# A change to a kernel

A Trainium2 kernel in raw Bass. Each change is traced through the code before it is run; then its result is given, and at the end why.

## The inputs

The reference program's inputs, by name, type and shape:

~~~text
x: float32 [16, 56, 128]
ctx_1024: float32 [16, 1500, 128]
mask_Bx1xSxS2_if1: int32 [16, 1, 56, 1500]
g_xattn: float32 [2]
g_ffn: float32 [2]
L0_xattn_Wv: float32 [8, 8]
L0_xattn_Wk: float32 [8, 8]
L0_xattn_Wq: float32 [8, 8]
L0_xattn_Wo: float32 [128, 128]
L0_xattn_bo: float32 [128]
L0_ffn_gate_w: float32 [128, 8]
L0_ffn_sh_gate: float32 [128, 256]
L0_ffn_sh_up: float32 [128, 256]
L0_ffn_sh_down: float32 [256, 128]
L0_ffn_rt_gate: float32 [8, 128, 256]
L0_ffn_rt_up: float32 [8, 128, 256]
L0_ffn_rt_down: float32 [8, 256, 128]
L1_xattn_Wq: float32 [1024, 128]
L1_xattn_bq: float32 [1024]
L1_xattn_Wkv: float32 [2048, 128]
L1_xattn_bkv: float32 [2048]
L1_xattn_Wo: float32 [128, 1024]
L1_xattn_bo: float32 [128]
L1_ffn_w_gate: float32 [512, 128]
L1_ffn_w_up: float32 [512, 128]
L1_ffn_w_down: float32 [128, 512]
~~~

## The kernel

This version passes the check below. Parts that the changes do not touch are left out, as marked.

~~~python
import concourse.bass as bass
from concourse import mybir
from contextlib import ExitStack
import math
import struct
F32 = mybir.dt.float32
F16 = mybir.dt.float16
BF16 = mybir.dt.bfloat16
I32 = mybir.dt.int32
ALU = mybir.AluOpType
ACT = mybir.ActivationFunctionType
AX = mybir.AxisListType
def wait(engine, semaphore, value):
    if not isinstance(value, int) or value > 0:
        engine.wait_ge(semaphore, value)
def flamingo_kernel(nc, x, ctx_in, mask, g_xattn, g_ffn,
                    wv0, wk0, wq0, wo0, bo0, gate_w, sh_gate, sh_up, sh_down, rt_gate, rt_up, rt_down,
                    wq1, bq1, wkv1, bkv1, wo1, bo1, w_gate, w_up, w_down, out):
    B, S, E = x.shape
    S2 = ctx_in.shape[1]
    H = 16
    D0 = E // H
    D1 = wq1.shape[0] // H
    KC = 12
    KP = S2 // KC
    ROWS = H * S
    NTOK = B * S
    TT = NTOK // 128
    HALF = NTOK // 2
    G = 4
    HG = H // G
    GC = HG * S
    T0 = 8
    R0 = 2 * S
    HALF_ROWS = ROWS // 2
# ... lines 36 to 42 stand in the diff
    INNER0 = sh_gate.shape[1]
    IC = INNER0 // 128
# ... lines 45 to 51 stand in the diff
    W_SCALE = 2.0 ** 8
    ROUND = 1.5 * 2.0 ** 23
    LAST = B // 2 - 1
    EARLY = (B - 2) * S // 128
    ctx = ExitStack()
    with ctx:
        def sb(name, shape, dt=F32):
            return ctx.enter_context(nc.sbuf_tensor(name, shape, dt))
        sems = {}
        def sem(name):
            if name not in sems:
                sems[name] = ctx.enter_context(nc.semaphore(name))
            return sems[name]
        ident = sb("ident", [128, 128])
        ident16 = sb("ident16", [128, 128], F16)
# ... lines 67 to 74 stand in the diff
        expert_id = sb("expert_id", [128, NE])
        expert_row = sb("expert_row", [NE, NE, 128], F16)
# ... lines 77 to 82 left out
        block_t = sb("block_t", [128, NTOK])
# ... lines 84 to 87 left out
        gate_w_sb = sb("gate_w_sb", [128, NE])
        g_w = sb("g_w", [128, NE + 1, INNER0])
        u_w = sb("u_w", [128, NE + 1, INNER0])
# ... lines 91 to 115 left out
        e_row = [sb(f"e_row{p}", [128, S2]) for p in range(2)]
        neg_max = sb("neg_max", [128, T0])
        row_sum = sb("row_sum", [128, T0])
# ... lines 119 to 126 stand in the diff
            size = 1
            for n in shape[1:]:
                size *= n
            words = size if dt in (F32, I32) else (size + 1) // 2
            t = region[0:shape[0], at[0]:at[0] + words]
            at[0] += words
            assert at[0] <= REGION, at[0]
            if dt is not F32:
                t = t.bitcast(dt)
            if len(shape) > 2:
# ... lines 137 to 145 stand in the diff
        c_sum = [carve([KP, 8, 32]) for _ in range(2)]
        any_row = [carve([KP, S]) for _ in range(2)]
        u_raw = [carve([128, R0]) for _ in range(2)]
        inv_b = carve([128, R0])
# ... lines 150 to 170 stand in the diff
        wo0_sb = carve([128, E])
        wo0_t = carve([128, E])
        assert at[0] <= after_p0
        at[0] = 0
# ... lines 175 to 185 left out
        at[0] = 0
# ... lines 187 to 199 left out
        at[0] = before_p1
# ... lines 201 to 216 left out
        at[0] = 0
        xq = carve([128, TT, E], BF16)
        xq_t = carve([128, TT, 128], BF16)
        hq = carve([128, 2, INNER1], BF16)
# ... lines 221 to 227 stand in the diff
        bank = ctx.enter_context(nc.psum_tensor("bank", [128, 8, 512], F32))
        U_BANK = 7
        T_BANK = 6
        def score_banks1(par, t):
            first = 3 * ((t + par) % 2)
            return bank[:, first:first + 3, 0:4 * KP]
        def pair(u):
            return bank[:, 3 + 2 * (u % 2):5 + 2 * (u % 2), :]
        def pair_flat(u, dt=F32):
            t = pair(u).rearrange("p a b -> p (a b)")
            return t if dt is F32 else t.bitcast(dt)
# ... lines 239 to 247 stand in the diff
            k, at_b, at_par = RING0.index(what) - 2, b, par
            while True:
                if k < 0:
# ... lines 251 to 270 stand in the diff
                        pe.wait_ge(sem("block_done0"), at_b - 1)
                else:
                    pe.wait_ge(sem("neg_row0"), at_b * 2 + (n + 2))
                    if n == 1:
                        pe.wait_ge(sem("any_row0"), at_b + 2)
                return
        def wait_apart(engine, name, *waits):
            for semaphore, count in waits:
                wait(engine, semaphore, count)
            engine.sem_inc(sem(f"passed_{name}"), 1)
        def batches(engine, body):
            body(0, 0, True, False)
            body(1, 1, False, False)
            with engine.Fori(1, LAST) as i:
                body(i * 2, 0, False, False)
                body(i * 2 + 1, 1, False, False)
            body(B - 2, 0, False, False)
            body(B - 1, 1, False, True)
        def per_use(b, par, n):
            if isinstance(b, int):
                return ((b - par) // 2 + 1) * n
            return (b - par) * (n // 2) + n
# ... lines 293 to 306 left out
        def load(engine, name, pairs):
            for dst, src in pairs:
                few = src.shape[-1] * src.shape[0] <= 1024 or len(src.shape) == 2 and src.shape[1] <= 8
                engine.dma_start(dst, src, allow_slow_non_contiguous=few).then_inc(sem(name), 16)
        def sync_load_context(sp, b, par):
            wait_apart(sp, "sp", (sem("low0"), b - 1))
            wait_apart(sp, "sp", (sem("c_sum0"), b - 1))
# ... lines 314 to 329 stand in the diff
        def sync_turned_out(sp, b):
            wait_apart(sp, "sp", (sem("ct_done0_1"), b + 1))
            sp.dma_start(turned_rows[b], c_t0).then_inc(sem("turned_out0"), 16)
        def sync_turned_in(sp, b, par, n):
            if n == 0:
                wait_apart(sp, "sp", (sem("scores1"), (b - 1) * T1))
# ... lines 336 to 338 left out
                wait_apart(sp, "sp", (sem("pv_done1"), 4 * (b - 1)))
# ... lines 340 to 343 left out
        def sync_turn1(sp, b, par, t):
            grp = 0 if t < GROUPS1[1][0] else 1
            first = GROUPS1[grp][0]
            if t == first:
                wait_apart(sp, "sp", (sem("pv_done1"), 4 * (b - 1) + 2 * grp + 2))
            wait_apart(sp, "sp", (sem("low_done1"), b * T1 + t + 1))
# ... lines 350 to 354 left out
            wait_apart(sp, "sp", (sem("inverse_row1"), 2 * b + grp + 1))
# ... lines 356 to 359 left out
            wait_apart(sp, "sp", (sem("inverse_out1"), (2 * b + grp + 1) * 16))
            wait_apart(sp, "sp", (sem("u_scaled1"), 2 * b + grp))
# ... lines 362 to 365 left out
        def _(sp):
            load(sp, "in_x", [(x_tok[:], x.rearrange("b s e -> (b s) e").rearrange("(t p) e -> p t e", p=128))])
            for n, w in enumerate((wq0, wk0, wv0)):
                sp.dma_start(w8[:, n, :], w.unsqueeze(0).broadcast_to((H, D0, D0))).then_inc(sem("in_w8"), 16)
            load(sp, "in_w0", [(wo0_sb[:], wo0), (bo0_col[:], bo0.rearrange("(e o) -> e o", o=1))])
# ... lines 371 to 378 stand in the diff
                    kv = wkv1.rearrange("(k two part d) e -> two part d k e", two=2, part=2, d=D1)
# ... lines 380 to 406 stand in the diff
                    load(sp, "in_bv", [(bv1_col[64 * two:64 * two + 64], bkv[two, 1])])
                load(sp, "in_wf", [(wg_sb[:, 0], w_gate.rearrange("(j p) h -> p j h", p=128)),
# ... lines 409 to 424 stand in the diff
            for third in range(2):
# ... lines 426 to 460 left out
        @block.gpsimd
# ... lines 462 to 487 stand in the diff
            pool.memset(c_split0[:], 0.0).then_inc(sem("pad0"), 1)
# ... lines 489 to 495 stand in the diff
                pool.memset(c_sum[p][:], 0.0).then_inc(sem("pv_zero"), 1)
            pool.wait_ge(sem("pv_zero"), 4)
            for p in range(2):
                pool.memset(c_pv[p][:, :, :, 0:1], 1.0).then_inc(sem("pv_const"), 1)
                pool.memset(c_sum[p][:, :, 0:1], float(KC)).then_inc(sem("pv_const"), 1)
            def split0(b, par):
                wait_apart(pool, "pool", (sem(f"ctx_in0_{par}"), per_use(b, par, 16)), (sem("ct_turned0"), 2 * b),
                           (sem("split_out0"), 16 * b))
                source = c_in[par][:].rearrange("p c (g d) -> p c g d", g=G)
                high, low = c_split0[0:KP, :, 0], c_split0[0:KP, :, 1]
                pool.tensor_copy(high, source).then_inc(sem("high0"), 1)
# ... lines 507 to 516 stand in the diff
                pool.tensor_copy(c_pv[par][:, :, :, 1:17], c_in[par][:].rearrange("p c (j d) -> p c j d", d=16))\
                    .then_inc(sem("c_pv0"), 1)
            def context_sum0(b, par):
                pool.tensor_tensor(sum_6[:], c_in[par][:, 0:6, :], c_in[par][:, 6:12, :], ALU.add).then_inc(sem("sum_step0"), 1)
                pool.wait_ge(sem("sum_step0"), b * 3 + 1)
                pool.tensor_tensor(sum_3[:], sum_6[:, 0:3, :], sum_6[:, 3:6, :], ALU.add).then_inc(sem("sum_step0"), 1)
                pool.wait_ge(sem("sum_step0"), b * 3 + 2)
                pool.tensor_tensor(sum_1[:], sum_3[:, 0, :], sum_3[:, 1, :], ALU.add).then_inc(sem("sum_step0"), 1)
                pool.wait_ge(sem("sum_step0"), b * 3 + 3)
                pool.tensor_tensor(c_sum[par][:, :, 1:17], sum_1[:].rearrange("p (j d) -> p j d", d=16),
                                   sum_3[:, 2, :].rearrange("p (j d) -> p j d", d=16), ALU.add).then_inc(sem("c_sum0"), 1)
            def divide0(b, par, h):
                pool.wait_ge(sem("inv0"), b * 2 + (h + 1))
                if par == 0 and h == 0 and not (isinstance(b, int) and b < 2):
                    pool.wait_ge(sem("projected0"), b)
                pool.tensor_tensor(u0[:, par, h, :], u_raw[h][:], inv_b[:], ALU.mult).then_inc(sem("u_done0"), 1)
            split0(0, 0)
            mask0(0, 0)
# ... lines 535 to 557 stand in the diff
            def low_weights(third):
# ... lines 559 to 590 left out
            wait(pe, sem("const"), 1)
# ... lines 592 to 594 left out
        def pe_block_turn(pe, ready, tiles, where, name="block_ready"):
            pe.wait_ge(sem(name), ready)
            for t in tiles:
                pe.transpose(where(t), block_t[:, 128 * t:128 * (t + 1)], ident[:]).then_inc(sem("block_turned"), 1)
        def pe_norm_half(pe, tiles):
            pe.wait_ge(sem("ln_norm"), TT * 2 + tiles[-1] + 1)
# ... lines 601 to 613 stand in the diff
                last = pe.matmul(place[:, 0, R0 * t:R0 * (t + 1)], negc[:, t:t + 1].broadcast_to((R0, 128)), ident16[0:R0, 0:R0],
# ... lines 615 to 619 left out
        def pe_st0(pe, b, par, h, i):
# ... lines 621 to 636 stand in the diff
                wait(pe, sem("u_raw0"), b * 2 + h)
                pe.wait_ge(sem("c_sum0"), b + 1)
                pe.wait_ge(sem("any_row0"), b + 1)
            pe.wait_ge(sem("exp0"), b * (2 * NP) + (NP * h + i + 1))
# ... lines 641 to 659 left out
            last.then_inc(sem("projected0"), 2)
        def pe_prep0(pe, b, n, place):
            pe.wait_ge(sem("low0"), b + 1)
            if isinstance(b, int) and b == 0 and n == 0:
                pe.wait_ge(sem("const"), 3)
            into = place.rearrange("p a b -> p (a b)").bitcast(F16)
            for c in range(KC):
                last = pe.transpose(into[:, 128 * c:128 * (c + 1)],
                                    c_split0[:, c, n].rearrange("p g d -> p (g d)"), ident16[:])
            last.then_inc(sem("ct_turned0"), 1)
# ... lines 670 to 673 left out
        def pe_turn1(pe, b, par, t, u, after_proj=False):
# ... lines 675 to 728 left out
        def _(pe):
# ... lines 730 to 733 left out
# ... lines 734 to 765 stand in the diff
                    after = (b, par, 1) if h == 0 else (b + 1, 1 - par, 0)
                    has_before, has_after = h == 1 or not first, h == 0 or not last
                    for i in range(NP):
                        if has_before:
                            pe_pv0(pe, *before, i)
# ... lines 771 to 779 stand in the diff
                            if h == 0 and par == 1 and not (isinstance(b, int) and b < 3):
                                pe_proj0(pe, b - 1, ring0("spread", h))
# ... lines 782 to 790 stand in the diff
# ... lines 791 to 793 left out
            wait_ring0(pe, B, 0, "spread", 0)
# ... lines 795 to 806 left out
            def heads4(two, k, n, lhs, rhs, name):
                rows = slice(64 * two, 64 * two + 64)
# ... lines 809 to 822 left out
            pe.wait_ge(sem("in_ffn0"), 16 * 5)
# ... lines 824 to 1017 left out
            act.wait_ge(sem("st0"), b * (2 * NP) + (NP * h + i + 1))
# ... lines 1019 to 1027 left out
            act.wait_ge(sem("projected0"), b)
# ... lines 1029 to 1040 left out
        def act_high1(act, b, par, t, u):
            grp = 0 if t < GROUPS1[1][0] else 1
            at = t - GROUPS1[grp][0]
# ... lines 1044 to 1048 left out
        def act_inverse1(act, b, grp):
            act.wait_ge(sem("inverse_turned1"), 2 * b + grp + 1)
            wait(act, sem("inverse_out1"), (2 * b + grp) * 16)
            a, z = GROUPS1[grp]
            act.copy(inverse_row[0:z - a], inverse_turned()[0:z - a]).then_inc(sem("inverse_row1"), 1)
        def act_context0(act, b, par, n, place):
# ... lines 1055 to 1062 stand in the diff
        def _(act):
            def load_table(function):
                act.activation(warm[:], ones_f[:, 0:1], function).then_inc(sem("warm"), 1)
# ... lines 1066 to 1071 left out
            act.copy(wo0_t[:], bank[:, 3, 0:E]).then_inc(sem("w0_sb"), 1)
# ... lines 1073 to 1080 stand in the diff
            load_table(ACT.Exp)
            def layer0(b, par, first, last):
                for h in range(2):
                    for i in range(NP):
# ... lines 1085 to 1094 stand in the diff
                part = slice(3 * third, 3 * third + 3)
                for w, split in ((g_w, g_split), (u_w, u_split)):
                    act.copy(split[:, part, 0, :], w[:, part, :]).then_inc(sem("gu_high"), 1)
            act.wait_ge(sem("gu_scaled"), 2)
            act.wait_ge(sem("st0"), B * 2 * NP)
# ... lines 1100 to 1254 left out
        def dve_norm(dve, number, tiles):
            dve.wait_ge(sem("ln_rstd"), number + 1)
            for t in tiles:
                dve.tensor_scalar(x_norm[:, t, :], x_tok[:, t, :], mean_var[:, t, 0:1], rstd[:, t:t + 1],
                                  ALU.subtract, ALU.mult).then_inc(sem("ln_norm"), 1)
        def dve_residual(dve, turned, gate, tiles, where):
            dve.wait_ge(sem("block_turned"), turned)
            for t in tiles:
# ... lines 1263 to 1284 stand in the diff
                dve.tensor_copy(any_row[par][:], place[0:KP, 1, 0:S]).then_inc(sem("any_row0"), 1)
# ... lines 1286 to 1314 left out
        def dve_low1(dve, b, par, t):
# ... lines 1316 to 1319 left out
            half = halves1[(t + par) % 2]
            dve.tensor_tensor(half[:, 1, :, 0:KP], e_row[(t + par) % 2][:].rearrange("p (c k) -> p c k", c=KC),
                              half[:, 0, :, 0:KP], ALU.subtract).then_inc(sem("low_done1"), 1)
# ... lines 1323 to 1350 stand in the diff
                                block_diag[:, 2, :].rearrange("p (a j o d) -> p a j o d", a=2, j=4, o=2)[:, a, :, odd, :])\
                    .then_inc(sem("w0_place"), 1)
# ... lines 1353 to 1364 stand in the diff
            dve_max0(dve, 0, 0, 4)
            def layer0(b, par, first, last):
                for h in range(2):
                    after = (b, par, 1) if h == 0 else (b + 1, 1 - par, 0)
                    has_after = h == 0 or not last
                    if has_after:
                        dve_max0(dve, after[0], after[1], 4 * after[2] + 1)
                    if not first:
                        dve_inv0(dve, b - 1, h, ring0("spread", h))
                    if has_after:
                        for t in (2, 3):
                            dve_max0(dve, after[0], after[1], 4 * after[2] + t)
                        dve_neg0(dve, *after, ring0("neg", h))
                    if not last:
                        dve_max0(dve, b + 1, 1 - par, 4 * h)
# ... lines 1380 to 1474 left out
            for n in range(2 * H):
                h, half = n % H, n // H
# ... lines 1477 to 1485 left out
            for half in halves1:
# ... lines 1487 to 1493 stand in the diff
                    nxt = (b, par, t + 1) if t < T1 - 1 else (b + 1, 1 - par, 0)
# ... lines 1495 to 1509 left out
            def quantise(call, a, z):
                dve.wait_ge(sem("ln_norm"), 3 * TT + z)
                done = 9 * call
                amax, scale, x = x_amax[:, a:z], x_qscale[:, a:z], x_norm[:, a:z]
# ... lines 1514 to 1586 left out
~~~

## The check

Each version is built for the chip and then run in the instruction-level simulator with its race detector on. The run must end, and the outputs must be finite and agree with the reference within bounds. A version can fail by a data race, a semaphore race, a deadlock, NaN or inf, wrong values, a read of memory that it has not written, or a refusal by the build. The simulator fills memory that was never written with NaN and refuses most reads of bytes that still belong to an earlier tile.

## Change 1, to the kernel above

~~~diff
--- before.py
+++ after.py
@@ -36,7 +36,10 @@
     NP = KC // 2
     FOLD = 64.0
     FOLD_MAX = 60000.0
-    MASKED = 1e19
+    MASKED = 1e9
+    MASK_ROW = 60000.0
+    HP = H // 2
+    KS = 33 + 2 * D0 + S
     T1 = ROWS // 128
     UC = KC // 2
     NE = gate_w.shape[1]
@@ -45,7 +48,6 @@
     INNER1 = w_gate.shape[0]
     JC = INNER1 // 128
     EPS = 1e-5
-    NEG = -1e20
     SCALE0 = float(E) ** -0.5
     SCALE1 = float(D1) ** -0.5
     LIFT = 14.0 * math.log(2.0)
@@ -67,8 +69,8 @@
         ones_f = sb("ones_f", [128, 128])
         half_neg = sb("half_neg", [128, TT])
         head_of = sb("head_of", [128, H])
-        place = sb("place", [128, HG, 32])
-        row_of = sb("row_of", [R0, H // 2, S], BF16)
+        inverse_row = sb("inverse_row", [4, 128])
+        row_of = sb("row_of", [S, HP, S], F16)
         negc = sb("negc", [R0, 4], F16)
         unfold = sb("unfold", [128, 4])
         none_valid = sb("none_valid", [R0, 1], F16)
@@ -119,8 +121,9 @@
         row_inv = sb("row_inv", [128, 2, T1])
         neg_shift = sb("neg_shift", [128, T1])
         lift = sb("lift", [128, 1])
-        masked = e_row[0][0:R0, :]
-        REGION = 35072
+        mask_in = e_row[1][0:S].bitcast(I32)
+        bank_max = sb("bank_max", [128, T0, 3])
+        REGION = 35080
         region = sb("region", [128, REGION])
         at = [0]
         def carve(shape, dt=F32):
@@ -137,9 +140,9 @@
                 dims = [f"d{n}" for n in range(len(shape) - 1)]
                 t = t.rearrange(f"p ({' '.join(dims)}) -> p {' '.join(dims)}", **dict(zip(dims, shape[1:])))
             return t
-        q0_flat = carve([97, B * ROWS + 128 - R0], F16)
+        q0_flat = carve([KS, B * ROWS + 128 - R0], F16)
         q0 = q0_flat[:, 0:B * ROWS].rearrange("q (b r) -> q b r", b=B)
-        c_stack = [carve([97, G, KC, 128], F16) for _ in range(2)]
+        c_stack = [carve([KS, HP, KC, 128], F16) for _ in range(2)]
         hole_at = at[0]
         u0 = carve([128, 2, 2, R0])
         out0_w = carve([128, 4, 128])
@@ -150,21 +153,19 @@
         sum_3 = carve([KP, 3, E])
         sum_1 = carve([KP, E])
         split_at = B * ROWS + H * 128
-        assert at[0] <= split_at
-        at[0] = split_at
-        c_split0 = carve([128, KC, 2, G, 32], F16)
-        c_t0 = carve([128, 2, KC, 128], F16)
-        mask_in = carve([R0, S2], I32)
-        mask_flat = [carve([R0, S2 + 4], BF16) for _ in range(2)]
-        mask_bias = [m[:, 0:S2].rearrange("q (c k) -> q c k", c=KC) for m in mask_flat]
+        c_split0, c_t0 = (w[:].rearrange("p e i -> p (e i)")[:, 0:KC * 128].bitcast(F16) for w in (g_w, u_w))
+        c_split0 = c_split0.rearrange("p (c n g d) -> p c n g d", c=KC, n=2, g=G)
+        c_t0 = c_t0.rearrange("p (n c k) -> p n c k", n=2, c=KC)
         before_p0 = at[0]
         p0 = carve([KP, KC, HALF_ROWS])
         after_p0 = at[0]
         c_pv = [carve([KP, KC, 8, 32]) for _ in range(2)]
         sum_6 = carve([KP, 6, E])
         spread_w = carve([128, 4, 32])
+        mask_rows = [carve([S, KC, 128], F16), e_row[0][0:S].bitcast(F16)[:, 0:KC * 128]
+                     .rearrange("p (c k) -> p c k", c=KC)]
         at[0] = before_p0
-        a_heads = carve([128, H, 3, 32])
+        a_heads = carve([128, HP, 2, 64])
         v_heads = carve([128, 4, 128])
         w8 = carve([128, 3, D0])
         block_diag = carve([128, 3, E])
@@ -221,7 +222,6 @@
         hq_t = carve([128, 2, JC, 128], BF16)
         silu1 = carve([128, 2, INNER1])
         act1 = carve([128, 2, INNER1])
-        inverse_row = place[0:4].rearrange("p g d -> p (g d)")
         split_rows = nc.dram_tensor("split_rows", [B, KP, KC, 2, E], F16, kind="Internal").ap()
         turned_rows = nc.dram_tensor("turned_rows", [B, 128, 2, KC, 128], F16, kind="Internal").ap()
         inverse_rows = nc.dram_tensor("inverse_rows", [2, ROWS], F32, kind="Internal").ap()
@@ -239,9 +239,9 @@
         def pair_chunks(u, cols):
             return pair_flat(u)[0:KP, 0:UC * 128].rearrange("p (c n) -> p c n", n=128)[:, :, 0:cols]
         block = ctx.enter_context(nc.Block())
-        RING0 = [("s", 0, 0), ("prep", 0), ("s", 0, 1), ("spread", 0), ("s", 0, 2), ("prep", 1), ("s", 0, 3), ("s", 0, 4),
-                 ("s", 0, 5), ("neg", 0), ("s", 1, 0), ("s", 1, 1), ("spread", 1), ("s", 1, 2), ("s", 1, 3), ("s", 1, 4),
-                 ("s", 1, 5), ("neg", 1)]
+        RING0 = [("s", 0, 0), ("s", 0, 1), ("spread", 0), ("s", 0, 2), ("s", 0, 3), ("s", 0, 4), ("s", 0, 5), ("neg", 0),
+                 ("s", 1, 0), ("s", 1, 1), ("prep", 0), ("spread", 1), ("s", 1, 2), ("s", 1, 3), ("prep", 1),
+                 ("s", 1, 4), ("s", 1, 5), ("neg", 1)]
         def ring0(*what):
             return pair(RING0.index(what))
         def wait_ring0(pe, b, par, *what):
@@ -251,20 +251,17 @@
                     k, at_b, at_par = k + len(RING0), b - 1, 1 - par
                 fixed = isinstance(at_b, int)
                 if fixed and at_b < 0:
-                    if k % 2 == 0:
-                        pe.wait_ge(sem("any_row0"), 1)
-                    else:
-                        pe.wait_ge(sem("ct_done0_1"), 1)
+                    pe.wait_ge(sem(f"ct_done0_{k % 2}"), 2)
                     return
                 kind, n = RING0[k][:2]
-                if fixed and (kind == "spread" and at_b == 0 or kind == "prep" and at_b >= B - 1
+                if fixed and (kind == "spread" and at_b == 0 or kind == "prep" and at_b >= B - 2 or kind == "s" and at_b == B
                               or kind == "neg" and n == 1 and at_b == B - 1):
                     k -= 2
                     continue
                 if kind == "s":
                     pe.wait_ge(sem("exp0"), at_b * (2 * NP) + (NP * n + RING0[k][2] + 1))
                 elif kind == "prep":
-                    pe.wait_ge(sem(f"ct_done0_{n}"), at_b + 2)
+                    pe.wait_ge(sem(f"ct_done0_{n}"), at_b + 3)
                 elif kind == "spread":
                     pe.wait_ge(sem("inv0"), at_b * 2 + (n - 1))
                     if n == 0 and at_par == 1 and not (fixed and at_b < 3):
@@ -314,16 +311,19 @@
             sp.dma_start(c_in[par][:], ctx_in[b].rearrange("(p c) e -> p c e", c=KC)).then_inc(sem(f"ctx_in0_{par}"), 16)
         def sync_load_mask(sp, b):
             wait_apart(sp, "sp", (sem("mask_done"), b))
-            for two in range(2):
-                sp.dma_start(mask_in[two * S:(two + 1) * S, :], mask[b, 0]).then_inc(sem("mask_in"), 16)
+            sp.dma_start(mask_in, mask[b, 0]).then_inc(sem("mask_in"), 16)
         def sync_stack(sp, b, par):
             wait_apart(sp, "sp", (sem("st0"), (b - 1) * (2 * NP)))
-            for n in range(2):
-                wait_apart(sp, "sp", (sem(f"ct_done0_{n}"), b + 1))
-                for g in range(G):
-                    for at in ((0, 64), (32,))[n]:
-                        sp.dma_start(c_stack[par][at:at + 32, g], c_t0[32 * g:32 * g + 32, n])\
-                            .then_inc(sem(f"stack{par}_{g}"), 16)
+            wait_apart(sp, "sp", (sem("turned_out0"), 16 * (b + 1)))
+            wait_apart(sp, "sp", (sem("mask_done"), b + 1))
+            for half in range(2):
+                pairs = slice(4 * half, 4 * half + 4)
+                turned = turned_rows[b].rearrange("(g p) n c k -> p n g (c k)", p=2 * D0)
+                for at, n in ((0, 0), (2 * D0, 1), (33, 0)):
+                    sp.dma_start(c_stack[par][at:at + 2 * D0, pairs].rearrange("p g c k -> p g (c k)"), turned[:, n, pairs])\
+                        .then_inc(sem(f"stack{par}_{half}"), 16)
+                sp.dma_start(c_stack[par][KS - S:KS, pairs], mask_rows[par].unsqueeze(1).broadcast_to((S, 4, KC, 128)))\
+                    .then_inc(sem(f"stack{par}_{half}"), 16)
         def sync_split_out(sp, b):
             wait_apart(sp, "sp", (sem("low0"), b + 1))
             sp.dma_start(split_rows[b], c_split0[0:KP].rearrange("p c n g d -> p c n (g d)")).then_inc(sem("split_out0"), 16)
@@ -371,8 +371,32 @@
             sync_load_context(sp, 0, 0)
             sync_load_mask(sp, 0)
             sync_load_context(sp, 1, 1)
+            sp.wait_ge(sem("const_set"), 1)
+            for p in range(2):
+                sp.dma_start(c_stack[p][32:33].rearrange("p g c k -> p g (c k)"),
+                             block_t[0:1, 0:KC * 64].bitcast(F16).unsqueeze(1).broadcast_to((1, HP, KC * 128)))\
+                    .then_inc(sem("stack_const"), 16)
+            sp.wait_ge(sem("const"), 6)
+            sp.dma_start(q0_flat[KS - S:KS, 0:B * ROWS].rearrange("q (n r) -> q n r", r=HALF_ROWS),
+                         row_of[:].rearrange("p h s -> p (h s)").unsqueeze(1).broadcast_to((S, 2 * B, HALF_ROWS)))\
+                .then_inc(sem("stack_const"), 16)
             def layer0(b, par, first, last):
-                if last:
+                ahead = B - b if isinstance(b, int) else B
+                if ahead > 1:
+                    sync_stack(sp, b + 1, 1 - par)
+                if ahead > 3:
+                    sync_load_mask(sp, b + 3)
+                if ahead > 2:
+                    sync_split_out(sp, b + 2)
+                    sync_turned_out(sp, b + 2)
+                if ahead > 3:
+                    sync_load_context(sp, b + 3, 1 - par)
+                if ahead == 2:
+                    sp.wait_ge(sem("split_out0"), 16 * B)
+                    sp.wait_ge(sem("turned_out0"), 16 * B)
+                    load(sp, "in_ffn0", [(gate_w_sb[:], gate_w)])
+                    load_ffn0(g_w, rt_gate, sh_gate)
+                    load_ffn0(u_w, rt_up, sh_up)
                     sp.wait_ge(sem("st0"), (B - 3) * 2 * NP)
                     load(sp, "in_w1", [(wo1_sb[:], wo1.rearrange("e (k p) -> e k p", p=128)),
                                        (wq1_sb[:], wq1.rearrange("(k p) e -> p k e", p=128))])
@@ -380,27 +404,14 @@
                     for two in range(2):
                         load(sp, "in_w1", [(wk1_sb[64 * two:64 * two + 64], kv[two, 0]),
                                            (wv1_sb[64 * two:64 * two + 64], kv[two, 1])])
-                else:
-                    sync_split_out(sp, b + 1)
-                    if not (isinstance(b, int) and b + 2 >= B):
-                        sync_load_context(sp, b + 2, par)
-                    sync_stack(sp, b + 1, 1 - par)
-                    sync_turned_out(sp, b + 1)
-                    if not (isinstance(b, int) and b + 2 >= B):
-                        sync_load_mask(sp, b + 2)
-                    if first:
-                        load(sp, "in_ffn0", [(gate_w_sb[:], gate_w)])
-                        load_ffn0(g_w, rt_gate, sh_gate)
-                    elif isinstance(b, int) and b == 1:
-                        load_ffn0(u_w, rt_up, sh_up)
-                    elif isinstance(b, int):
-                        load_small()
+                if ahead == 1:
+                    load_small()
             def load_ffn0(w, routed, shared):
                 load(sp, "in_ffn0", [(w[:, 0:NE, :], routed.rearrange("e h i -> h e i")), (w[:, NE, :], shared)])
             def load_small():
                 bq = bq1.rearrange("(k two p) -> two p k", two=2, p=D1)
                 bkv = bkv1.rearrange("(k two part d) -> two part d k", two=2, part=2, d=D1)
-                sp.wait_ge(sem("const_0"), 11)
+                sp.wait_ge(sem("const_0"), 10)
                 load(sp, "in_w1", [(bq1_pad[0:64, :, 0], bq[0]), (bq1_pad[64:128, :, 1], bq[1]),
                                    (bo1_col[:], bo1.rearrange("(e o) -> e o", o=1))])
                 for two in range(2):
@@ -409,16 +420,27 @@
                                    (wg_sb[:, 1], w_up.rearrange("(j p) h -> p j h", p=128)),
                                    (wg_sb[:, 2], w_down.rearrange("h (j p) -> h j p", p=128))])
             sync_split_out(sp, 0)
+            sync_turned_out(sp, 0)
             sync_stack(sp, 0, 0)
-            sync_turned_out(sp, 0)
             sync_load_mask(sp, 1)
-            batches(sp, layer0)
+            sync_split_out(sp, 1)
+            sync_load_context(sp, 2, 0)
+            sync_load_mask(sp, 2)
+            sync_turned_out(sp, 1)
+            layer0(0, 0, True, False)
+            layer0(1, 1, False, False)
+            with sp.Fori(1, LAST - 1) as i:
+                layer0(i * 2, 0, False, False)
+                layer0(i * 2 + 1, 1, False, False)
+            for b in range(B - 4, B):
+                layer0(b, b % 2, False, b == B - 1)
             sp.wait_ge(sem("split_out0"), 16 * B)
             sp.wait_ge(sem("turned_out0"), 16 * B)
             sp.wait_ge(sem("st0"), B * 2 * NP)
             load(sp, "in_down0", [
                 (d_w[:, 0:NE].rearrange("p e c h -> p (e c) h"), rt_down.rearrange("e (c p) h -> p (e c) h", p=128)),
                 (d_w[:, NE], sh_down.rearrange("(c p) h -> p c h", p=128))])
+            sp.wait_ge(sem("projected0"), B)
             for n in range(2):
                 sync_turned_in(sp, 0, 0, n)
             sp.wait_ge(sem("w_tern"), 3)
@@ -462,26 +484,22 @@
         def _(pool):
             for m in (bq1_pad, ident, ident16, ident_b, expert_row, spread_w, row_of):
                 pool.memset(m[:], 0.0).then_inc(sem("const_0"), 1)
-            for m in (ones_f, head_of, place):
+            for m in (ones_f, head_of):
                 pool.memset(m[:], 1.0).then_inc(sem("const_0"), 1)
             pool.memset(half_neg[:], -0.5).then_inc(sem("const_0"), 1)
-            pool.wait_ge(sem("const_0"), 11)
+            pool.wait_ge(sem("const_0"), 10)
             for m in (ident, ident16, ident_b):
                 pool.affine_select(out=m[:], in_=m[:], compare_op=ALU.not_equal, fill=1.0, base=0,
                                    pattern=[[-1, 128]], channel_multiplier=1).then_inc(sem("const"), 1)
             pool.affine_select(out=head_of[:], in_=head_of[:], compare_op=ALU.is_ge, fill=0.0, base=0,
                                pattern=[[-D0, H]], channel_multiplier=1).then_inc(sem("const"), 1)
-            pool.affine_select(out=place[:], in_=place[:], compare_op=ALU.is_ge, fill=0.0, base=0,
-                               pattern=[[-D0, HG], [1, 32]], channel_multiplier=0).then_inc(sem("const"), 1)
             pool.affine_select(out=spread_w[:], in_=spread_w[:], compare_op=ALU.not_equal, fill=1.0, base=0,
                                pattern=[[-32, 4], [0, 32]], channel_multiplier=1).then_inc(sem("const"), 1)
-            pool.affine_select(out=row_of[:], in_=row_of[:], compare_op=ALU.not_equal, fill=1.0, base=0,
-                               pattern=[[0, H // 2], [-1, S]], channel_multiplier=1).then_inc(sem("const"), 1)
-            pool.wait_ge(sem("const"), 7)
+            pool.affine_select(out=row_of[:], in_=row_of[:], compare_op=ALU.not_equal, fill=MASK_ROW, base=0,
+                               pattern=[[0, HP], [-1, S]], channel_multiplier=1).then_inc(sem("const"), 1)
+            pool.wait_ge(sem("const"), 6)
             pool.affine_select(out=head_of[:], in_=head_of[:], compare_op=ALU.is_ge, fill=0.0, base=D0 - 1,
                                pattern=[[D0, H]], channel_multiplier=-1).then_inc(sem("const"), 1)
-            pool.affine_select(out=place[:], in_=place[:], compare_op=ALU.is_ge, fill=0.0, base=D0 - 1,
-                               pattern=[[D0, HG], [-1, 32]], channel_multiplier=0).then_inc(sem("const"), 1)
             pool.affine_select(out=expert_row[:], in_=expert_row[:], compare_op=ALU.not_equal, fill=1.0, base=0,
                                pattern=[[-1, NE], [0, 128]], channel_multiplier=1).then_inc(sem("const"), 1)
             pool_rstd(pool, 0, 0, (0, TT))
@@ -489,7 +507,7 @@
             for e in range(NE):
                 pool.memset(expert_id[:, e:e + 1], float(e - NE)).then_inc(sem("const"), 1)
             for p in range(2):
-                pool.memset(mask_flat[p][:, S2:S2 + 4], 0.0).then_inc(sem("pad0"), 1)
+                pool.memset(mask_rows[p], 0.0).then_inc(sem("pad0"), 1)
             pool.wait_ge(sem("pad0"), 3)
             for p in range(2):
                 pool.memset(c_pv[p][:], 0.0).then_inc(sem("pv_zero"), 1)
@@ -507,10 +525,12 @@
                 pool.wait_ge(sem("high0"), b + 1)
                 pool.tensor_tensor(low, source, high, ALU.subtract).then_inc(sem("low0"), 1)
             def mask0(b, par):
-                wait_apart(pool, "pool", (sem("mask_in"), (b + 1) * 32), (sem("max_done0"), (b - 1) * T0),
-                           (sem("st0"), (b - 1) * (2 * NP)))
-                pool.tensor_scalar(mask_bias[par][:], mask_in[:].rearrange("q (p c) -> q c p", c=KC),
-                                   0.0, NEG, ALU.is_equal, ALU.mult).then_inc(sem("mask_done"), 1)
+                wait_apart(pool, "pool", (sem("mask_in"), 16 * (b + 1)))
+                if not (isinstance(b, int) and b < 2):
+                    for half in range(2):
+                        wait_apart(pool, "pool", (sem(f"stack{par}_{half}"), per_use(b - 2, par, 64)))
+                pool.tensor_scalar(mask_rows[par][:, :, 0:KP], mask_in.rearrange("q (p c) -> q c p", c=KC),
+                                   0.0, -MASK_ROW, ALU.is_equal, ALU.mult).then_inc(sem("mask_done"), 1)
             def context_pv0(b, par):
                 wait_apart(pool, "pool", (sem(f"ctx_in0_{par}"), per_use(b, par, 16)), (sem("pv_done0"), 2 * (b - 1)),
                            (sem("pv_const"), 4))
@@ -535,23 +555,22 @@
             split0(1, 1)
             context_pv0(0, 0)
             context_sum0(0, 0)
+            mask0(1, 1)
             def layer0(b, par, first, last):
-                if not last:
-                    mask0(b + 1, 1 - par)
+                if not (isinstance(b, int) and b + 2 >= B):
+                    mask0(b + 2, par)
+                    split0(b + 2, par)
                 if not first:
                     divide0(b - 1, 1 - par, 0)
-                if not (isinstance(b, int) and b + 2 >= B):
-                    split0(b + 2, par)
                 if not last:
                     context_pv0(b + 1, 1 - par)
+                    context_sum0(b + 1, 1 - par)
                 if not first:
                     divide0(b - 1, 1 - par, 1)
-                if not last:
-                    context_sum0(b + 1, 1 - par)
-                if isinstance(b, int) and b >= B - 2:
+                if last:
                     pool.wait_ge(sem("in_ffn0"), 16 * 5)
-                    w = (g_w, u_w)[b - (B - 2)]
-                    pool.tensor_scalar(w[:], w[:], W_SCALE, None, ALU.mult).then_inc(sem("gu_scaled"), 1)
+                    for w in (g_w, u_w):
+                        pool.tensor_scalar(w[:], w[:], W_SCALE, None, ALU.mult).then_inc(sem("gu_scaled"), 1)
             batches(pool, layer0)
             divide0(B - 1, 1, 0)
             divide0(B - 1, 1, 1)
@@ -601,13 +620,12 @@
             for t in tiles:
                 pe.transpose(in_bank_7(t), x_norm[:, t, :], ident[:]).then_inc(sem("ln_turned"), 1)
         def pe_rows0(pe, b, par, t):
-            if t % 2 == 0:
-                pe.wait_ge(sem(f"stack{par}_{t // 2}"), per_use(b, par, 48))
-            wait(pe, sem("max_done0"), b * T0 + t)
+            if t % 4 == 0:
+                pe.wait_ge(sem(f"stack{par}_{t // 4}"), per_use(b, par, 64))
             for k in range(3):
-                last = pe.matmul(bank[:, k, 0:4 * KP], q0_flat[0:96, bass.ds(b * ROWS + R0 * t, 128)],
-                                 c_stack[par][0:96, t // 2, 4 * k:4 * k + 4, 0:KP], start=True, stop=True)
-            last.then_inc(sem("scores0"), 1)
+                wait(pe, sem("bank_max0"), 3 * (b * T0 + t - 1) + k + 1)
+                pe.matmul(bank[:, k, 0:4 * KP], q0_flat[0:KS, bass.ds(b * ROWS + R0 * t, 128)],
+                          c_stack[par][0:KS, t, 4 * k:4 * k + 4, 0:KP], start=True, stop=True).then_inc(sem("scores0"), 1)
         def pe_neg0(pe, b, par, h, place):
             pe.wait_ge(sem("negc0"), b * 2 + (h + 1))
             for t in range(4):
@@ -621,16 +639,12 @@
             wait_ring0(pe, b, par, "s", h, i)
             if i == 0:
                 pe.wait_ge(sem("neg_row0"), b * 2 + (h + 1))
-                pe.wait_ge(sem("mask_done"), b + 1)
             for n in range(2):
                 c = 2 * i + n
-                into = ring0("s", h, i)[:, n, :]
-                pe.matmul(into[:, 0:HALF_ROWS], mask_flat[par][:, KP * c:KP * c + 128], row_of[:].rearrange("p h s -> p (h s)"),
-                          start=True, stop=False)
-                for g in range(2):
-                    rows = HALF_ROWS * h + GC * g
-                    last = pe.matmul(into[:, GC * g:GC * (g + 1)], c_stack[par][0:97, 2 * h + g, c, :],
-                                     q0[0:97, b, rows:rows + GC], start=False, stop=(g == 1))
+                for g in range(4):
+                    rows = HALF_ROWS * h + R0 * g
+                    last = pe.matmul(ring0("s", h, i)[:, n, R0 * g:R0 * (g + 1)], c_stack[par][0:KS, 4 * h + g, c, :],
+                                     q0[0:KS, b, rows:rows + R0], start=True, stop=True)
             last.then_inc(sem("st0"), 1)
         def pe_pv0(pe, b, par, h, i):
             if i == 0:
@@ -734,32 +748,37 @@
             pe.wait_ge(sem("in_w0"), 32)
             pe.transpose(bank[:, 3, 0:E], wo0_sb[:], ident[:]).then_inc(sem("w0_made"), 1)
             pe.wait_ge(sem("ln_t"), 2)
-            pe.wait_ge(sem("w0_place"), G)
+            pe.wait_ge(sem("w0_place"), 6)
             for n in range(2 * H):
                 h, half = n // 2, n % 2
                 if n >= 3:
                     pe.wait_ge(sem("q0_low"), n - 2)
-                pe.matmul(bank[0:96, n % 3, 0:HALF], a_heads[:, h].rearrange("p a b -> p (a b)"),
+                pe.matmul(bank[0:64, n % 3, 0:HALF], a_heads[:, h // 2, h % 2],
                           x_norm_t[:, HALF * half:HALF * (half + 1)], start=True, stop=True)\
                     .then_inc(sem("q0_made"), 1)
                 if n == 8:
-                    pe.wait_ge(sem("w0_place"), G + 4)
+                    pe.wait_ge(sem("w0_place"), 6 + 4)
                     pe.wait_ge(sem("w0_sb"), 1)
                     for k in range(4):
                         last = pe.matmul(bank[:, 4, 128 * k:128 * (k + 1)], v_heads[:, k, :], wo0_t[:],
                                          start=True, stop=True)
                     last.then_inc(sem("w0_made"), 1)
-                if n == 20:
+                if n == 12:
                     pe.wait_ge(sem("w0_sb"), 2)
                     for k in range(2):
                         pe_prep0(pe, 0, k, pair(k))
             pe.wait_ge(sem("q0_low"), 2 * H)
-            pe.wait_ge(sem("const_set"), 4)
+            pe.wait_ge(sem("const_set"), 3)
+            pe.wait_ge(sem("stack_const"), 48)
             for t in range(4):
                 pe_rows0(pe, 0, 0, t)
             pe.wait_ge(sem("ct_done0_0"), 1)
             pe_neg0(pe, 0, 0, 0, pair(0))
             pe_rows0(pe, 0, 0, 4)
+            pe.wait_ge(sem("any_row0"), 1)
+            pe_prep0(pe, 1, 0, pair(0))
+            pe.wait_ge(sem("ct_done0_1"), 1)
+            pe_prep0(pe, 1, 1, pair(1))
             def layer0(b, par, first, last):
                 for h in range(2):
                     before = (b, par, 0) if h == 1 else (b - 1, 1 - par, 1)
@@ -771,9 +790,9 @@
                         if i in (1, 4) and has_after:
                             pe_rows0(pe, after[0], after[1], 4 * after[2] + (1 if i == 1 else 3))
                         pe_st0(pe, b, par, h, i)
-                        if i == 0 and h == 0 and not last:
-                            wait_ring0(pe, b, par, "prep", 0)
-                            pe_prep0(pe, b + 1, 0, ring0("prep", 0))
+                        if i in (1, 3) and h == 1 and not (isinstance(b, int) and b + 2 >= B):
+                            wait_ring0(pe, b, par, "prep", i // 2)
+                            pe_prep0(pe, b + 2, i // 2, ring0("prep", i // 2))
                         if i == 1 and not first:
                             wait_ring0(pe, b, par, "spread", h)
                             pe_spread0(pe, b - 1, h, ring0("spread", h))
@@ -782,9 +801,6 @@
                         if i == 2:
                             if has_after:
                                 pe_rows0(pe, after[0], after[1], 4 * after[2] + 2)
-                            if h == 0 and not last:
-                                wait_ring0(pe, b, par, "prep", 1)
-                                pe_prep0(pe, b + 1, 1, ring0("prep", 1))
                     if has_after:
                         wait_ring0(pe, b, par, "neg", h)
                         pe_neg0(pe, *after, ring0("neg", h))
@@ -1055,8 +1071,6 @@
             act.wait_ge(sem("ct_turned0"), 2 * b + n + 1)
             if not (isinstance(b, int) and b == 0):
                 act.wait_ge(sem("turned_out0"), 16 * b)
-                for g in range(G):
-                    act.wait_ge(sem(f"stack{1 - par}_{g}"), per_use(b - 1, 1 - par, 48))
             act.copy(c_t0[:, n].rearrange("p c k -> p (c k)"),
                      place.rearrange("p a b -> p (a b)").bitcast(F16)[:, 0:KC * 128]).then_inc(sem(f"ct_done0_{n}"), 1)
         @block.scalar
@@ -1073,8 +1087,8 @@
             for n in range(2 * H):
                 h, half = n // 2, n % 2
                 act.wait_ge(sem("q0_made"), n + 1)
-                act.copy(q0[0:96, 8 * half:8 * half + 8, S * h:S * (h + 1)],
-                         bank[0:96, n % 3, 0:HALF].rearrange("p (b s) -> p b s", s=S)).then_inc(sem("q0_high"), 1)
+                act.copy(q0[0:33 + 2 * D0, 8 * half:8 * half + 8, S * h:S * (h + 1)],
+                         bank[0:33 + 2 * D0, n % 3, 0:HALF].rearrange("p (b s) -> p b s", s=S)).then_inc(sem("q0_high"), 1)
                 if n == 10:
                     act.wait_ge(sem("w0_made"), 3)
                     act.copy(out0_w[:].rearrange("p a e -> p (a e)"), bank[:, 4, :]).then_inc(sem("w0_sb"), 1)
@@ -1085,10 +1099,12 @@
                         if i == NP - 1 and (h == 1 or not first):
                             act_u0(act, *((b, par, 0) if h == 1 else (b - 1, 1 - par, 1)))
                         act_exp0(act, b, par, h, i)
-                        if h == 0 and i in (0, 2) and not last:
-                            act_context0(act, b + 1, 1 - par, i // 2, ring0("prep", i // 2))
+                        if h == 1 and i in (1, 3) and not (isinstance(b, int) and b + 2 >= B):
+                            act_context0(act, b + 2, par, i // 2, ring0("prep", i // 2))
                         if h == 0 and i == 1 and par == 1 and not (isinstance(b, int) and b < 3):
                             act_block0(act, b - 1, ring0("spread", 0))
+            for n in range(2):
+                act_context0(act, 1, 1, n, pair(n))
             batches(act, layer0)
             act_u0(act, B - 1, 1, 1)
             def gu_high(third):
@@ -1263,22 +1279,21 @@
                 dve.scalar_tensor_tensor(x_tok[:, t, :], where(t), tanh_g[:, gate:gate + 1], x_tok[:, t, :],
                                          ALU.mult, ALU.add).then_inc(sem("residual"), 1)
         def dve_max0(dve, b, par, t):
-            if t == 0:
-                dve.wait_ge(sem("mask_done"), b + 1)
-            wait_apart(dve, "dve", (sem("scores0"), b * T0 + t + 1))
-            dve.tensor_tensor_reduce(out=masked.rearrange("p (a k) -> p a k", a=3),
-                                     in0=bank[0:R0, 0:3, 0:4 * KP],
-                                     in1=mask_bias[par][:].rearrange("p (a c) k -> p a (c k)", a=3),
-                                     scale=-1.0, scalar=3.0e38, op0=ALU.add, op1=ALU.min,
-                                     accum_out=neg_max[0:R0, t:t + 1]).then_inc(sem("max_done0"), 1)
+            for k in range(3):
+                dve.wait_ge(sem("scores0"), 3 * (b * T0 + t) + (k + 1))
+                dve.tensor_reduce(bank_max[0:R0, t, k:k + 1], bank[0:R0, k, 0:4 * KP], AX.X, ALU.max)\
+                    .then_inc(sem("bank_max0"), 1)
         def dve_neg0(dve, b, par, h, place):
-            dve.wait_ge(sem("max_done0"), b * T0 + (4 * h + 4))
+            dve.wait_ge(sem("bank_max0"), 3 * (b * T0) + 3 * (4 * h + 4))
+            dve.tensor_reduce(neg_max[0:R0, 4 * h:4 * h + 4], bank_max[0:R0, 4 * h:4 * h + 4, :], AX.X, ALU.max, negate=True)\
+                .then_inc(sem("max_done0"), 1)
+            dve.wait_ge(sem("max_done0"), b * 2 + (h + 1))
             if h == 0:
                 dve.scalar_tensor_tensor(none_valid[:], neg_max[0:R0, 0:1], MASKED, ones_f[0:R0, 0:1], ALU.is_ge, ALU.mult)
             dve.scalar_tensor_tensor(negc[:], neg_max[0:R0, 4 * h:4 * h + 4], FOLD_MAX * FOLD, unfold[0:R0, :], ALU.min, ALU.mult)\
                 .then_inc(sem("negc0"), 1)
             dve.wait_ge(sem("neg_turned0"), b * 2 + (h + 1))
-            dve.tensor_copy(q0[96:97, b, HALF_ROWS * h:HALF_ROWS * (h + 1)], place[96:97, 0, 0:HALF_ROWS])\
+            dve.tensor_copy(q0[32:33, b, HALF_ROWS * h:HALF_ROWS * (h + 1)], place[32:33, 0, 0:HALF_ROWS])\
                 .then_inc(sem("neg_row0"), 1)
             if h == 0:
                 wait(dve, sem("pv_done0"), (b - 1) * 2)
@@ -1323,28 +1338,27 @@
         @block.vector
         def _(dve):
             fold_twice = struct.unpack("<f", struct.pack("<I", 0x54005400))[0]
-            for p in range(2):
-                row = c_stack[p][96:97].rearrange("p g c k -> p (g c k)").bitcast(F32)
-                dve.memset(row, fold_twice).then_inc(sem("const_set"), 1)
+            dve.memset(block_t[0:1, 0:KC * 64], fold_twice).then_inc(sem("const_set"), 1)
             dve.memset(q0_flat[:, B * ROWS:], 0.0).then_inc(sem("const_set"), 1)
             dve.memset(unfold[:], 1.0 / FOLD).then_inc(sem("const_set"), 1)
             dve_stats(dve, 0, range(TT))
             dve.wait_ge(sem("in_w8"), 16 * 3)
-            dve.wait_ge(sem("const"), 10)
+            dve.wait_ge(sem("const"), 8)
+            dve.memset(a_heads[:], 0.0).then_inc(sem("v_const"), 1)
+            dve.memset(v_heads[:], 0.0).then_inc(sem("v_const"), 1)
             for n in range(3):
                 dve.tensor_tensor(block_diag[:, n, :].rearrange("p (h d) -> p h d", d=D0),
                                   w8[:, n, :].unsqueeze(1).broadcast_to((128, H, D0)),
                                   head_of[:].unsqueeze(2).broadcast_to((128, H, D0)), ALU.mult).then_inc(sem("diag"), 1)
             dve_norm(dve, 0, range(TT))
             dve.wait_ge(sem("diag"), 3)
+            dve.wait_ge(sem("v_const"), 2)
             dve.wait_ge(sem("w0_made"), 1)
-            dve.memset(v_heads[:], 0.0).then_inc(sem("v_const"), 1)
-            for g in range(G):
-                shape = (128, HG, 3, 32)
-                dve.tensor_tensor(a_heads[:, HG * g:HG * (g + 1)],
-                                  bank[:, 2, 32 * g:32 * g + 32].unsqueeze(1).unsqueeze(1).broadcast_to(shape),
-                                  place[:].unsqueeze(2).broadcast_to(shape), ALU.mult).then_inc(sem("w0_place"), 1)
-            dve.wait_ge(sem("v_const"), 1)
+            for at in (0, 2 * D0, 33):
+                for o in range(2):
+                    dve.tensor_copy(a_heads[:, :, o, at + D0 * o:at + D0 * (o + 1)],
+                                    bank[:, 2, 0:E].rearrange("p (g o d) -> p g o d", o=2, d=D0)[:, :, o, :])\
+                        .then_inc(sem("w0_place"), 1)
             for n in range(4):
                 a, odd = n // 2, n % 2
                 dve.tensor_copy(v_heads[:, n, :].rearrange("p (j r) -> p j r", r=32)[:, :, 1 + D0 * odd:1 + D0 * (odd + 1)],
@@ -1353,12 +1367,12 @@
             for n in range(2 * H):
                 h, half = n // 2, n % 2
                 dve.wait_ge(sem("q0_high"), n + 1)
-                low = q0[64:96, 8 * half:8 * half + 8, S * h:S * (h + 1)]
-                dve.tensor_tensor(low, bank[64:96, n % 3, 0:HALF].rearrange("p (b s) -> p b s", s=S), low,
+                low = q0[32:33 + 2 * D0, 8 * half:8 * half + 8, S * h:S * (h + 1)]
+                dve.tensor_tensor(low, bank[32:33 + 2 * D0, n % 3, 0:HALF].rearrange("p (b s) -> p b s", s=S), low,
                                   ALU.subtract).then_inc(sem("q0_low"), 1)
-                if n == 20:
+                if n == 12:
                     dve_context(dve, (0, 1))
-            dve.wait_ge(sem("const_set"), 4)
+            dve.wait_ge(sem("const_set"), 3)
             for t in range(4):
                 dve_max0(dve, 0, 0, t)
             dve_neg0(dve, 0, 0, 0, pair(0))
@@ -1487,7 +1501,7 @@
                 for n in range(2):
                     dve.memset(half[:, n, :, KP:128], 0.0).then_inc(sem("const_set"), 1)
             dve.memset(lift[:], LIFT).then_inc(sem("const_set"), 1)
-            dve.wait_ge(sem("const_set"), 9)
+            dve.wait_ge(sem("const_set"), 8)
             dve_max1(dve, 0, 0, 0)
             def layer1(b, par, first, last):
                 for t in range(T1):
~~~

### Trace

1. Inventory, in diff order.
- Constants: `MASKED` 1e9, `MASK_ROW` 60000, `HP`, `KS = 33 + 2*D0 + S`; `NEG` goes. `place` goes; `inverse_row`, `bank_max`, f16 `row_of` arrive.
- Space: `REGION` is 35080. `c_stack` holds 8 pairs by `KS` rows. `c_split0`/`c_t0` alias `g_w`/`u_w`, and `mask_in` and `mask_rows[1]` alias `e_row`.
- `RING0` is reordered and preps run two batches ahead.
- SP: stack from `turned_rows`, new constant DMAs, new loop split. Pool: constants, `mask0`, layer order.
- PE: per-bank `rows0`, mask folded into K, `a_heads` 64 wide. ACT: context moved. DVE: per-bank max, row 32, `q0_low` rows 32:49.

2. Sizes. `8*half:8*half+8` gives B=16; E=128, H=16, D0=8. The old `assert at[0] <= split_at` reads 143S+7744 <= 256S+2048, so S>=51. HALF=8S<=512 gives S<=64, and 16S must divide by 128. S is 56 or 64; the exact `REGION` decides. With S=56: `q0_flat` 7176 words, `c_stack` 12288 (19464), then 16S+1536=2432 (21896), `p0` 5376 (27272), `c_pv` 6144 (33416), `sum_6` 768 (34184), `spread_w` 128 (34312), mask row 768 (35080). It equals `REGION`, so S=56, R0=112, KS=105. Outside the region only 24 words are added by `bank_max`; the full SBUF total cannot be formed.

3. Does `block_t[0:1, 0:KC*64]` fit? 768 words against NTOK=896: yes. Its bitcast gives 1536 f16 of 64.0, matching `p g (c k)`. SP waits `const_set` 1, the first DVE memset; PE waits `stack_const` 48, three DMAs. The later block writes are behind that PE wait.

4. Aliases. `c_split0` needs 12*2*4*32 f16 = 1536 words, and `c_t0` 1536. The FFN loads over them wait `split_out0` 256 and `turned_out0` 256. The last turned store followed `ct_done0_1` 16, hence every transpose of `c_split0`. Closed.

5. Contraction rows. `a_heads` places columns at 0, 16 and 33, each with D0*o. Rows 0:32 of q are high, 33:49 low, row 32 zero. The stack holds high, low, constant, high, mask (49:105). Products are high*high, high*low and low*high. The DVE subtraction starts at partition 32 in both PSUM and SBUF, 17 rows. All 105 rows are written before the first matmul; columns KP:128 come from zeroed `c_split0` and mask memsets, so no NaN enters.

6. Does `rows0` now wrongly include row 32? At that time the row is 0 (0-0) for its tile. DVE writes it for half h only after `bank_max0` reaches 3*bT0+3*(4h+4), so the reads are done. Tile 3 reads 16 columns of tile 4, and tile 7 columns of the next batch; both precede those columns' writes.

7. Mask values. A masked key adds 60000*(-60000) = -3.6e9; both factors fit f16. A fully masked row yields neg_max near 3.6e9 >= 1e9, and the clamp 3.84e6 leaves exp at 0, as wanted. Valid keys add 0.

8. `bank_max0`: at b=0,t=0 thresholds are -2,-1,0 and are skipped. At t=1, k=0 the value is 1. DVE waits `scores0` 3*(bT0+t)+k+1, which matches one increment per matmul. PE and DVE stay on different banks or are ordered. The final reduce waits for all twelve, and the reads of `neg_max` after it wait for its `max_done0`.

9. Ring. Indices: s00 0, s01 1, spread0 2, neg0 7, s11 9, prep0 10, spread1 11, s13 13, prep1 14, neg1 17. PE issue order agrees. b=0: s00 waits `ct_done0_0` 2, s01 `ct_done0_1` 2; both are the prologue preps of batch 1. s03 (4) skips the absent spread to s00. Middle: s12 waits prep(b+2) at b+3. b=14: prep is absent, skipped by `at_b >= B - 2`. After the loop, spread0 of B skips s00 and lands on s05 of h=1, b=15. Every case names the true last user.

10. Deadlock in the prologue? Order needed: low0 1, PE preps at n==12 (wait `w0_sb` 2, from ACT n==10, which needs `w0_made` from n==8), `turned_out(0)`, stack(0), `load_mask(1)`. Pool does `split0(1)` and `context_sum0(0)` before `mask0(1)`, so `low0` 2, `c_sum0` 1 and `mask_done` 2 arrive in SP's order. ACT runs `act_context0(1, ...)` before its batches. No cycle.

11. Steady state, batch b. Pool `mask0(b+2)` needs stack(b), issued in SP iteration b-1 after batch b-2 finished. `split0(b+2)` needs context b+2 (SP iteration b-1, after `turned_out(b+1)`, from PE batch b-1). PE preps b+2 at h=1. SP stack(b+1) needs `st0` 12b and `turned_out0` 16(b+2). `load_context(b+3)` needs `c_sum0` b+2, which Pool reaches in iteration b. SP covers 0,1, then 2..11, then 12..15; b=13 stores 15 and b=14 loads the weights. The chain moves forward only.

12. Do shared DMA counts race? `turned_out(b+2)` is issued after SP waited for 16(b+2), so one store is outstanding. `stack` uses 4 DMAs = 64 per half, and the next use of a parity waits for `st0`. The Trainium skill on DMA says only the full count means landed; each wait is for a full count. The DRAM read of `turned_rows` follows that wait.

13. Counters. `const_0` 7+2+1=10. `const` 6, then 8. `pad0` 3. `const_set` 3, then 4+1=8. `w0_place` 6+4. `in_ffn0` 5 DMAs. `const` afterwards rises by NE from 8, not 10; waits on it in left-out lines cannot be seen.

14. Weight loads. `in_w1` still follows `sync_stack(15)`, which waits `st0` 168, as before. Destinations of layer 1 are left out; `turned_in` gains a `projected0` wait. `place` and `NEG` have no remaining printed use.

15. Forecast. No printed line gives a fault. The riskiest new access is the weight load over `c_split0`/`c_t0`, closed by `sp.wait_ge(sem("turned_out0"), 16 * B)`; next is row 32 within K, closed by the `bank_max0` wait. The residual risk is in unseen `const` waits and overlays. A pass is expected.

Verdict before the run: it passes the check (chance of passing: 73 in 100).

### Result

The version passed the check. It also gave the right result on a Trainium2 chip.

## Why change 1 passed

A near version failed with a data race:

~~~text
RaceCondition: Serialization hazard (Pool instruction with Q7 core 4 reading SBUF partitions 64-79 then Pool instruction with Q7 core 0 reading SBUF partitions 64-79): the earlier instruction is Pool instruction #53 and engine Pool is only synchronized with Pool instructions through #52 when the current instruction issues; two Q7 cores both reading, or both writing, the same 16 SBUF partitions at the same time can corrupt data and hang the Pool engine (seen on trn2 hardware). Make the Pool engine wait for the earlier instruction's completion before it issues the current one.
Earlier instruction:
[cut]
~~~

From that version to this one (the hunks that bear on the fault; 5 others are left out):

~~~diff
--- before.py
+++ after.py
@@ -122,9 +122,7 @@
         neg_shift = sb("neg_shift", [128, T1])
         lift = sb("lift", [128, 1])
-        mask_in = [e_row[1][64 * p:64 * p + S].bitcast(I32) for p in range(2)]
-        mask_rows = [e_row[0][64 * p:64 * p + S].bitcast(F16)[:, 0:KC * 128].rearrange("p (c k) -> p c k", c=KC)
-                     for p in range(2)]
+        mask_in = e_row[1][0:S].bitcast(I32)
         bank_max = sb("bank_max", [128, T0, 3])
-        REGION = 35072
+        REGION = 35080
         region = sb("region", [128, REGION])
         at = [0]
@@ -165,4 +163,6 @@
         sum_6 = carve([KP, 6, E])
         spread_w = carve([128, 4, 32])
+        mask_rows = [carve([S, KC, 128], F16), e_row[0][0:S].bitcast(F16)[:, 0:KC * 128]
+                     .rearrange("p (c k) -> p c k", c=KC)]
         at[0] = before_p0
         a_heads = carve([128, HP, 2, 64])
@@ -310,7 +310,7 @@
             wait_apart(sp, "sp", (sem("c_sum0"), b - 1))
             sp.dma_start(c_in[par][:], ctx_in[b].rearrange("(p c) e -> p c e", c=KC)).then_inc(sem(f"ctx_in0_{par}"), 16)
-        def sync_load_mask(sp, b, par):
-            wait_apart(sp, "sp", (sem("mask_done"), b - 1))
-            sp.dma_start(mask_in[par], mask[b, 0]).then_inc(sem(f"mask_in_{par}"), 16)
+        def sync_load_mask(sp, b):
+            wait_apart(sp, "sp", (sem("mask_done"), b))
+            sp.dma_start(mask_in, mask[b, 0]).then_inc(sem("mask_in"), 16)
         def sync_stack(sp, b, par):
             wait_apart(sp, "sp", (sem("st0"), (b - 1) * (2 * NP)))
@@ -524,9 +526,9 @@
                 pool.tensor_tensor(low, source, high, ALU.subtract).then_inc(sem("low0"), 1)
             def mask0(b, par):
-                wait_apart(pool, "pool", (sem(f"mask_in_{par}"), per_use(b, par, 16)))
+                wait_apart(pool, "pool", (sem("mask_in"), 16 * (b + 1)))
                 if not (isinstance(b, int) and b < 2):
                     for half in range(2):
                         wait_apart(pool, "pool", (sem(f"stack{par}_{half}"), per_use(b - 2, par, 64)))
-                pool.tensor_scalar(mask_rows[par][:, :, 0:KP], mask_in[par].rearrange("q (p c) -> q c p", c=KC),
+                pool.tensor_scalar(mask_rows[par][:, :, 0:KP], mask_in.rearrange("q (p c) -> q c p", c=KC),
                                    0.0, -MASK_ROW, ALU.is_equal, ALU.mult).then_inc(sem("mask_done"), 1)
             def context_pv0(b, par):
~~~

The easiest place to break is Pool's new mask work. Both parities now start at partition 0: `mask_in = e_row[1][0:S].bitcast(I32)`, and `mask_rows` holds one `carve([S, KC, 128], F16)` plus `e_row[0][0:S]`. The printed Pool context operands (`c_in`, `c_sum`, `sum_6`) also start at 0, so each Q7 core keeps its own 16 partitions from one instruction to the next.

The near version put parity 1 at `e_row[1][64 * p:64 * p + S]`. Cores are counted from the operand's start partition, so core 0 read partitions 64-79 there, while core 4 of an earlier start-0 instruction read the same ones. The message names that clash and says Pool was synchronized only through #52 when the earlier instruction was #53. The pair is likely `mask0(1, 1)` behind the last add of `context_sum0(0, 0)`; the cut message does not name them. The waits in `mask0` are on DMA semaphores and do not order it behind that add.

The rule comes from the message, with the cores counted from the operand's start partition. It agrees with the Trainium skill on GPSIMD, where consecutive Pool instructions are no barrier between cores.

Sharing one input buffer stays safe through `wait_apart(sp, "sp", (sem("mask_done"), b))` before each load and `(sem("mask_in"), 16 * (b + 1))` before each read.

The trace in hindsight. The forecast rested on steps 4, 6, 8, 9 and 11, among others: the weight load over `c_split0`/`c_t0`, row 32, the per-bank counts, the ring and the Pool/SP order. Recounted, they hold: ring indices 10 and 14 for the preps, the in-loop range 2..11, 64 per stack half, and a region sum of 35080 at S=56. The trace never asked at which partition Pool's operands start, the one risk the near run exposes, so its pass was not fully argued. Steps 13 and 14 left the `const` waits and the layer 1 overlays to left-out lines, and step 2 left the full SBUF total open; the passing run settles these for the check. The chip result is reported separately and was right.

To carry over. When a change moves a Pool operand to another start partition, list which Q7 core touches each 16 partitions there and in the Pool instructions before it, and look for a completion wait wherever the core differs.
